# Bidirectional selective-scan block with adaLN modulation and a gated feed-forward network

A Trainium2 kernel in raw Bass, and a series of changes to it. Each change is traced through the code, then its result is given.

The kernel walks the 16 batch rows as a software pipeline of bodies: `pre`, `first`, a device loop of `mid`, `last` and `tail`. Each scanning body runs 128 units, 64 state indices for each of two directions, and every unit has two halves. TensorE spreads the B and C rows into `rows_ps`, ScalarE copies them to the `rows_sp` ring and computes decays, VectorE drives and scans `state`, GpSimd multiplies by the C rows, and TensorE accumulates into `y_ps`. Between these, TensorE, ScalarE and VectorE run `side` steps for the projections, the norms and the feed-forward network of this and neighbouring rows. Counting semaphores order the engines; `of_body` and `Signal` turn a body and a position within it into the count to wait for.

## The inputs

The reference program's inputs, by name, type and shape:

~~~text
L0_attn_x: float32 [16, 512, 256]
L0_attn_ln1_w: float32 [256]
L0_attn_ln1_b: float32 [256]
L0_attn_ln2_w: float32 [256]
L0_attn_ln2_b: float32 [256]
L0_attn_m1_W_in: float32 [1024, 256]
L0_attn_m1_conv_w: float32 [512, 4]
L0_attn_m1_conv_b: float32 [512]
L0_attn_m1_W_xp: float32 [144, 512]
L0_attn_m1_W_dt: float32 [512, 16]
L0_attn_m1_dt_b: float32 [512]
L0_attn_m1_A_log: float32 [512, 64]
L0_attn_m1_D: float32 [512]
L0_attn_m1_W_out: float32 [256, 512]
L0_attn_m2_W_in: float32 [1024, 256]
L0_attn_m2_conv_w: float32 [512, 4]
L0_attn_m2_conv_b: float32 [512]
L0_attn_m2_W_xp: float32 [144, 512]
L0_attn_m2_W_dt: float32 [512, 16]
L0_attn_m2_dt_b: float32 [512]
L0_attn_m2_A_log: float32 [512, 64]
L0_attn_m2_D: float32 [512]
L0_attn_m2_W_out: float32 [256, 512]
L0_ffn_w1_w: float32 [1024, 256]
L0_ffn_w1_s: float32 [1024]
L0_ffn_w2_w: float32 [1024, 256]
L0_ffn_w2_s: float32 [1024]
L0_ffn_h1_w: float32 [1024, 1024]
L0_ffn_h1_s: float32 [1024]
L0_ffn_h2_w: float32 [1024, 1024]
L0_ffn_h2_s: float32 [1024]
L0_ffn_w3_w: float32 [256, 1024]
L0_ffn_w3_s: float32 [256]
L0_c: float32 [16, 256]
L0_wmod: float32 [256, 1536]
~~~

## The kernel

This version passes the check below. Parts that the changes do not touch are left out, as marked.

~~~python
from contextlib import ExitStack
import concourse.bass as bass
from concourse import mybir
F32 = mybir.dt.float32
F32R = mybir.dt.float32r
ALU = mybir.AluOpType
ACT = mybir.ActivationFunctionType
P = 128
BATCH, T, D = 16, 512, 256
E = 2 * D
N = 64
RANK = D // 16
HID = 1024
TAPS = 4
EPS = 1e-5
EC = E // P
DC = D // P
HC = HID // P
TT = T // P
PAD = TAPS - 1
UNITS = 2 * N
HALVES = 2 * UNITS
DECAY_RING, STATE_RING, ROW_RING = 3, 7, 3
KIND_PARTS = {
    "pre": ("next",),
    "first": ("o0", "p1", "next"),
    "mid": ("early", "o0", "late", "p1", "next"),
    "last": ("early", "o0", "late", "p1"),
    "tail": ("early", "late"),
}
SCAN_PARTS = ("first", "mid", "last")
FOLDS = ((50, 0), (90, 0), (94, 1))
P1_AT, X_AT, NEXT_AT = 6, 66, 81
O1_AT, MIX_AT, N_AT, H_AT, O0_AT, G_AT, W_AT = 2, 13, 24, 46, 78, 83, 117
GAP_F, GAP_HG = 8, (4, 4)
GAPS = {"p1": (2, 1, 2), "next": (2, 1, 2)}
def projection_steps(part, s):
    gap_x, gap_d, gap_z = GAPS[part]
    pe = [(s, part, "T0", 1), (s + 1, part, "T1", 1)]
    act = [(s, part, "T0", 1), (s + 1, part, "T1", 1)]
    dve = []
    for m in range(EC):
        pe.append((s + 2 + gap_x * m, part, f"X{m}", 1))
        act.append((s + 2 + gap_x * m, part, f"X{m}", 2))
        dve += [(s + 3 + gap_x * m + i, part, f"conv{m}{i}", 1 + i) for i in range(2)]
    s += 6 + gap_x * (EC - 1)
    act.append((s, part, "xc", 1))
    pe += [(s + 1, part, "BC", 0), (s + 2, part, "BC", 1)]
    act.append((s + 2, part, "BC", 2))
    dve.append((s + 3, part, "BC", 2))
    pe += [(s + 4, part, "L", 0), (s + 5, part, "L", 1)]
    act.append((s + 5, part, "L", 1))
    for m in range(EC):
        pe.append((s + 7 + gap_d * m, part, f"D{m}", 1))
        act.append((s + 7 + gap_d * m, part, f"D{m}", 1))
    s += 8 + gap_d * (EC - 1)
    act += [(s, part, "abs", 1), (s + 1, part, "exp", 1), (s + 2, part, "one", 1)]
# ... lines 58 to 65 left out
def norm_steps(part, name, s):
    dve = [(s, part, name + "_stats", TT), (s + 1, part, name + "_aggr", TT), (s + 3, part, name + "_norm", 4 + TT),
           (s + 5, part, name + "_scale", 1), (s + 6, part, name + "_shift", 1)]
    return [(s + 2, part, name + "_rstd", 2)], dve
# ... lines 70 to 112 left out
PE_P, PE_Q, ACT_SIDE, DVE_SIDE = side_steps()
PE_STEPS = sorted([(*x, "p") for x in PE_P] + [(*x, "q") for x in PE_Q], key=lambda x: x[0])
def chunks():
    order = ([("early", "O1", "O1b")] + [("early", f"F{c}", f"F{4 * c + 3}") for c in range(4)]
             + [("early", f"H{m}", f"H{m}") for m in range(HC)] + [("o0", "O0", "O0b")]
             + [("late", f"G{m}", f"G{m}") for m in range(HC)] + [("late", "W0", "W1"), ("late", "W1", "W1")])
    read = {x[1:3]: x[0] for x in PE_Q}
    return [(0 if i < 2 else read[order[i - 2][0], order[i - 2][2]] + 1, *c) for i, c in enumerate(order)]
CHUNKS = chunks()
class At:
    def __init__(self, b, kind):
        self.b, self.kind = b, kind
    def has(self, part):
        return part in KIND_PARTS[self.kind]
class Signal:
    def __init__(self, sem, steps, by=1):
        self.sem, self.by = sem, by
        self.steps = steps
        self.total = {k: sum(n for _, part, _, n in steps if part in parts) for k, parts in KIND_PARTS.items()}
    def before(self, at):
        t = self.total
        ahead = {"pre": 0, "first": t["pre"], "mid": t["pre"] + t["first"],
                 "last": t["pre"] + t["first"] + (BATCH - 2) * t["mid"]}
        ahead["tail"] = ahead["last"] + t["last"]
        if at.kind == "mid":
            return (at.b - 1) * (t["mid"] * self.by) + ahead["mid"] * self.by
        return ahead[at.kind] * self.by
    def done(self, at, part, name, k=None):
        count = 0
        for _, p, n, ops in self.steps:
            if p not in KIND_PARTS[at.kind]:
                continue
            if (p, n) == (part, name) and ops:
                return self.before(at) + self.by * (count + (ops if k is None else k + 1))
            count += ops
        raise KeyError((part, name))
def adaln_kernel(nc, x, win, wxp, wdt, wout, f1, h1, h2, w3, cols, rows, c_t, wmod, consts, out):
    ctx = ExitStack()
    with ctx:
        def sb(name, shape, dt=F32):
            return ctx.enter_context(nc.sbuf_tensor(name, shape, dt))
        def sem(name):
            return ctx.enter_context(nc.semaphore(name))
        mod_dram = nc.dram_tensor("mod_rows", (BATCH, 6, D), F32, kind="Internal").ap()
        xn_dram = nc.dram_tensor("xn_rows", (BATCH, T, D), F32, kind="Internal").ap()
# ... lines 158 to 187 left out
        xa = sb("xa", [P, TT, D])
        x_t = sb("x_t", [P, DC, T])
        o_sb = sb("o_sb", [P, TT, D])
        xn_q = sb("xn_q", [P, TT, D])
        x_q = sb("x_q", [P, TT, D])
        n_t = xn_q[:].rearrange("p a d -> p (a d)").rearrange("p (k t) -> p k t", k=DC)
        hid1 = sb("hid1", [P, HC, T])
        hid2 = sb("hid2", [P, HC, T])
        stats = sb("stats", [P, 2, TT, 6])
        mv = sb("mv", [P, 2, TT, 2])
        ln_v = sb("ln_v", [P, 2, TT])
        rstd = sb("rstd", [P, 2, TT])
        newton = ln_v
        wdt_sb = [sz[0:RANK, 1, :] for sz in sz_sb]
        dt_low = [sz[0:RANK, 0, :] for sz in sz_sb]
        wmod_sb = hid1[:, 0:6, :].rearrange("p (k a) t -> p k (a t)", k=DC)
        silu_c = xa[:, 0, 0:DC * BATCH].rearrange("p (k b) -> p k b", k=DC)
        mod_sb = hid2[0:BATCH, 0:3, :].rearrange("p a t -> p (a t)")
        mod_a = hid2[0:BATCH, 3:6, :].rearrange("p a t -> p (a t)")
        y_ps = [ctx.enter_context(nc.psum_tensor(f"y_ps{c}", [P, T], F32)) for c in range(EC)]
        rows_ps = ctx.enter_context(nc.psum_tensor("rows_ps", [P, 2, T], F32))
        p_ps = ctx.enter_context(nc.psum_tensor("p_ps", [P, T], F32))
        q_ps = ctx.enter_context(nc.psum_tensor("q_ps", [P, T], F32))
        loaded = sem("loaded")
        setup_act, setup_dve, setup_pe, mod_stored = (sem(n) for n in ("setup_act", "setup_dve", "setup_pe",
                                                                       "mod_stored"))
        passed = sem("passed")
        rows_spread, rows_copied, decayed, driven, scanned, was_read, summed = (
            sem(n) for n in ("rows_spread", "rows_copied", "decayed", "driven", "scanned", "was_read", "summed"))
# ... lines 217 to 229 left out
        def chunk_slot(at, part, name):
            if at.kind == "first":
                return 0
            if at.kind == "tail" and part == "late":
                return 1 - mid_slot[part, name]
            return mid_slot[part, name]
        class ChunkSignal:
            def __init__(self):
                self.sems = [sem("wq_in0"), sem("wq_in1")]
            def counts(self, kind):
                at = At(None, kind)
                n = [0, 0]
                for _, part, name, _ in CHUNKS:
                    if at.has(part):
                        n[chunk_slot(at, part, name)] += 1
                return n
            def loaded(self, at, part, name):
                slot, count = chunk_slot(at, part, name), 0
                for _, p, nm, _ in CHUNKS:
# ... lines 249 to 261 left out
        sums = [q for q in range(HALVES) if q not in folded]
        def of_body(at, per_body, index):
            return at.b * per_body + index
        def read_done(at, kind, q):
            back, q = divmod(q, HALVES)
            return of_body(at, len(reads), back * len(reads) + reads.index((kind, q)) + 1) + 2 * ROW_RING
        def slot_free(at, q):
            last = last_user(q, STATE_RING)
            back, last = divmod(last, HALVES)
            if last in folded:
                return was_read, read_done(at, "fold", last + 2 + back * HALVES)
            return summed, of_body(at, len(sums), back * len(sums) + sums.index(last) + 1) + STATE_RING
        def last_user(q, ring, count=HALVES):
            if q >= ring:
                return q - ring
            return max(r for r in range(count) if r % ring == q) - count
        def chunk_view(at, part, name):
            w = wq_sb[:, chunk_slot(at, part, name), :]
            if name[0] in "OW":
                return w.rearrange("p (k n) -> p k n", k=4)
            if name[0] == "F":
                return w.rearrange("p (m w k n) -> p m w k n", m=2, w=2, k=DC)
            return w.rearrange("p (k n) -> p k n", k=HC)
        def bodies(eng, body):
            body(At(-1, "pre"))
            body(At(0, "first"))
            with eng.Fori(1, BATCH - 1) as b:
                body(At(b, "mid"))
            body(At(BATCH - 1, "last"))
            body(At(BATCH, "tail"))
        def last_unit(at):
            return UNITS if at.kind in SCAN_PARTS else 128
        block = ctx.enter_context(nc.Block())
        @block.sync
        def _(sp):
            sp.sem_inc(out_stored.sem, 16)
            sp.dma_start(cols_sb[:], cols).then_inc(loaded, 16)
            sp.dma_start(rows_sb[:], rows.partition_broadcast(P)).then_inc(loaded, 16)
            sp.dma_start(consts_sb[:], consts).then_inc(loaded, 16)
            sp.dma_start(wxp_sb[:], wxp).then_inc(loaded, 16)
            sp.dma_start(silu_c, c_t).then_inc(loaded, 16)
            sp.dma_start(wmod_sb, wmod).then_inc(loaded, 16)
            sp.wait_ge(setup_dve, 14)
            sp.dma_start(mod_dram.rearrange("b s d -> b (s d)"), mod_sb).then_inc(mod_stored, 16)
            sp.wait_ge(mod_stored, 16)
            def wait(s, value):
                sp.wait_ge(s, value)
                sp.sem_inc(passed, 1)
            def rows_of(t, b):
                return t[bass.ds(b, 1)].rearrange("a (tt p) d -> p (a tt) d", p=P)
            def load_wp(at, part, c):
                d = 1 if part == "p1" else 0
                if c == 0:
                    if at.kind != "pre":
                        wait(pe_p.sem, pe_p.before(at) if part == "p1" else pe_p.done(at, "p1", "Z3"))
                else:
                    wait(pe_p.sem, pe_p.done(at, part, "X3"))
                sp.dma_start(wp_sb[:], win[d, c]).then_inc(wp_in.sem, 16)
            def load_wdt(at, part):
                d = 1 if part == "p1" else 0
                wait(dve_side.sem, dve_side.done(at, part, "conv31"))
                sp.dma_start(wdt_sb[d], wdt[:, d, :]).then_inc(wdt_in.sem, 16)
            def load_chunk(at, i):
                _, part, name, _ = CHUNKS[i]
# ... lines 326 to 334 left out
                src = {"O": lambda: wout[n], "F": lambda: f1[n], "H": lambda: h1[n],
                       "G": lambda: h2[n], "W": lambda: w3[n]}[kind]()
                sp.dma_start(wq_sb[:, slot, :], src).then_inc(wq_in.sems[slot], 16)
            def load_next(at):
                if at.kind != "pre":
                    wait(pe_p.sem, pe_p.done(at, "p1", "T1"))
                    wait(xn_out.sem, xn_out.before(at))
                    wait(dve_side.sem, dve_side.before(at))
                nxt = at.b + 1
                sp.dma_start(xa[:], rows_of(x, nxt)).then_inc(x_in.sem, 16)
                sp.dma_start(mod_p[:], mod_dram[bass.ds(nxt, 1), 0:2, :].rearrange("a s d -> (a s) d")
                             .partition_broadcast(P)).then_inc(modp_in.sem, 16)
            def store_xn(at):
                wait(dve_side.sem, dve_side.done(at, "next", "h_shift"))
                sp.dma_start(rows_of(xn_dram, at.b + 1), xa[:]).then_inc(xn_out.sem, 16)
            def load_previous(at):
                wait(out_stored.sem, out_stored.before(at) + 16)
                wait(xn_out.sem, xn_out.before(at))
                prev = at.b - 1
                sp.dma_start(xn_q[:], rows_of(xn_dram, prev)).then_inc(q_in.sem, 16)
                sp.dma_start(x_q[:], rows_of(x, prev)).then_inc(q_in.sem, 16)
                sp.dma_start(mod_q[:], mod_dram[bass.ds(prev, 1), 2:6, :].rearrange("a s d -> (a s) d")
                             .partition_broadcast(P)).then_inc(q_in.sem, 16)
            def store_out(at):
                wait(dve_side.sem, dve_side.done(at, "late", "W1"))
                sp.dma_start(rows_of(out, at.b - 1), x_q[:]).then_inc(out_stored.sem, 16)
            def body(at):
                if at.has("early"):
                    load_previous(at)
                for unit in range(UNITS):
                    for i, c in enumerate(CHUNKS):
                        if c[0] == unit and at.has(c[1]):
                            load_chunk(at, i)
                    if unit == max(P1_AT - 5, 0) and at.has("p1"):
                        load_wp(at, "p1", 0)
                    if unit == P1_AT + 3 + 3 * GAPS["p1"][0] and at.has("p1"):
                        load_wp(at, "p1", 1)
                    if unit == P1_AT + 5 + 3 * GAPS["p1"][0] and at.has("p1"):
                        load_wdt(at, "p1")
                    if unit == X_AT - 8 and at.has("next"):
                        load_next(at)
                    if unit == NEXT_AT - 5 and at.has("next"):
                        load_wp(at, "next", 0)
                    if unit == NEXT_AT - 1 and at.has("next"):
                        store_xn(at)
                    if unit == NEXT_AT + 3 + 3 * GAPS["next"][0] and at.has("next"):
                        load_wp(at, "next", 1)
                    if unit == NEXT_AT + 5 + 3 * GAPS["next"][0] and at.has("next"):
                        load_wdt(at, "next")
                    if unit == W_AT + 8 and at.has("late"):
                        store_out(at)
# ... lines 386 to 389 left out
        def _(pe):
# ... lines 391 to 453 left out
            def network(at, part, name, quarter):
# ... lines 455 to 484 left out
                elif kind in "HG":
                    m, src = int(n), (hid1 if kind == "H" else hid2)
                    if quarter == 0:
                        if m == 0 and kind == "H":
                            pe.wait_ge(dve_side.sem, dve_side.done(at, part, "glu3"))
                        if m == 0 and kind == "G":
                            pe.wait_ge(act_side.sem, act_side.done(at, "early", "gelu1"))
                        pe.wait_ge(wq_in.sems[chunk_slot(at, part, name)], wq_in.loaded(at, part, name))
                    w = chunk_view(at, part, name)
                    for k in range(2 * quarter, 2 * quarter + 2):
                        mm = pe.matmul(q_ps[:], w[:, k, :], src[:, k, :], start=(k == 0), stop=(k == HC - 1))
                else:
                    i = int(n)
                    if i == 0 and quarter == 0:
                        pe.wait_ge(act_side.sem, act_side.done(at, part, "gelu3"))
                        for name in ("W0", "W1"):
                            pe.wait_ge(wq_in.sems[chunk_slot(at, part, name)], wq_in.loaded(at, part, name))
                    ws = [chunk_view(at, part, "W0"), chunk_view(at, part, "W1")]
                    r, tt = quarter // 2, 2 * i + quarter // 2
# ... lines 504 to 506 left out
                return mm
            def side(at, unit):
                for s, part, name, n, stream in PE_STEPS:
                    if s != unit or not at.has(part):
                        continue
                    first = min(x[0] for x in PE_STEPS if x[1:3] == (part, name))
                    mm = (project if stream == "p" else network)(at, part, name, s - first)
                    if n:
                        mm.then_inc((pe_p if stream == "p" else pe_q).sem, 1)
            def spread(at, unit):
                d, n = unit // N, unit % N
                if n == 0:
                    if d:
                        pe.wait_ge(dve_side.sem, dve_side.done(at, "p1", "BC"))
                    else:
                        pe.wait_ge(dve_side.sem, dve_side.before(at))
                pe.wait_ge(rows_copied, of_body(at, UNITS, unit) + 1)
                w = onehot[:, n:n + 1].to_broadcast([P, P])
                pe.matmul(rows_ps[:, 0, :], w, b_parts[d][:], start=True, stop=True)
                pe.matmul(rows_ps[:, 1, :], w, c_parts[d][:], start=True, stop=True).then_inc(rows_spread, 1)
            def accumulate(at, q):
                at_q = q % HALVES
                if at_q in folded:
                    return
                unit, h = at_q // 2, at_q % 2
                d, n = unit // N, unit % N
                if n == 0 and h == 0:
                    if d:
                        pe.wait_ge(dve_side.sem, dve_side.done(at, "o0", "Y0", EC - 1))
                    elif at.kind != "first":
                        pe.wait_ge(dve_side.sem, dve_side.done(at, "early", "Y1", EC - 1))
                pe.wait_ge(was_read, read_done(at, "fold" if at_q - 2 in folded else "read", q))
                for j in range(2):
                    mm = pe.matmul(y_ps[2 * h + j][:], ident, state[:, at_q % STATE_RING, j, :],
                                   start=(n == 0), stop=(n == N - 1))
                mm.then_inc(summed, 1)
            def body(at):
                scans = at.kind in SCAN_PARTS
                if scans:
                    spread(at, 0)
                    spread(at, 1)
                for unit in range(UNITS):
                    behind = (2 * unit - 2, 2 * unit - 1) if unit or at.kind in ("mid", "last", "tail") else ()
                    if unit == 0:
                        for q in behind:
                            accumulate(at, q)
                    if scans and unit + 2 < UNITS:
                        spread(at, unit + 2)
                    side(at, unit)
                    if scans and unit:
                        for q in behind:
                            accumulate(at, q)
            bodies(pe, body)
        @block.scalar
        def _(act):
            act.sem_inc(rows_copied, 1)
            act.wait_ge(loaded, 16 * 6)
            act.activation(silu_c, silu_c, ACT.Silu).then_inc(setup_act, 1)
            act.activation(onehot[:], consts_sb[:, 2 * P:2 * P + N], ACT.Copy).then_inc(setup_act, 1)
            act.activation(a_neg, a_neg, ACT.Exp).then_inc(setup_act, 1)
            act.wait_ge(setup_act, 3)
            act.activation(a_neg, a_neg, ACT.Copy, scale=-1.0).then_inc(setup_act, 1)
            act.wait_ge(setup_act, 4)
            act.wait_ge(setup_dve, 14)
            def side(at, unit):
                for s, part, name, _ in ACT_SIDE:
                    if s == unit and at.has(part):
                        step(at, part, name)
            def step(at, part, name):
                done = act_side.sem
                def after_pe(signal):
                    act.wait_ge(signal.sem, signal.done(at, part, name))
                if name.endswith("rstd"):
                    i = 0 if part == "next" else 1
                    act.wait_ge(dve_side.sem, dve_side.done(at, part, name[0] + "_aggr"))
                    act.activation(ln_v[:, i, :], mv[:, i, :, 1], ACT.Ln, bias=eps[:]).then_inc(done, 1)
                    act.wait_ge(done, act_side.done(at, part, name, 0))
                    act.activation(rstd[:, i, :], ln_v[:, i, :], ACT.Exp, scale=-0.5).then_inc(done, 1)
                elif part in ("p1", "next"):
                    d = 1 if part == "p1" else 0
                    kind, m = name[0], (int(name[1]) if name[1:].isdigit() else 0)
                    if kind == "T":
                        after_pe(pe_p)
                        act.activation(x_t[:, m, :], p_ps[:], ACT.Copy).then_inc(done, 1)
                    elif kind == "X":
                        after_pe(pe_p)
                        if m == 0 and at.kind != "pre":
                            act.wait_ge(driven, of_body(at, HALVES, 0 if d else 2 * N) + 1)
                            if d == 0:
                                act.wait_ge(pe_q.sem, pe_q.done(at, "o0", "O0b"))
                            elif at.kind != "first":
                                act.wait_ge(pe_q.sem, pe_q.done(at, "early", "O1b"))
                        act.activation(u_sb[d][:, m, :], p_ps[:], ACT.Copy).then_inc(done, 1)
                        act.wait_ge(done, act_side.done(at, part, name, 0))
                        act.activation(xc_sb[d][:, m, :], u_pad[d][:, m, 0:T], ACT.Identity, bias=conv_b[:, d, m:m + 1],
                                       scale=taps[:, d, m, 0:1]).then_inc(done, 1)
                    elif name == "xc":
                        act.wait_ge(dve_side.sem, dve_side.done(at, part, "conv31"))
                        act.activation(xc_sb[d][:], xc_sb[d][:], ACT.Silu).then_inc(done, 1)
                    elif name == "BC":
                        after_pe(pe_p)
                        if at.kind != "pre" and not (d and at.kind == "first"):
                            act.wait_ge(rows_spread, of_body(at, UNITS, 0 if d else N))
                        act.activation(b_parts[d][0:N, :], p_ps[0:N, :], ACT.Copy).then_inc(done, 1)
                        act.activation(c_parts[d][N:P, :], p_ps[N:P, :], ACT.Copy).then_inc(done, 1)
                    elif name == "L":
                        after_pe(pe_p)
                        act.activation(dt_low[d], p_ps[0:RANK, :], ACT.Copy).then_inc(done, 1)
                    elif kind == "D":
                        after_pe(pe_p)
                        if m == 0 and at.kind != "pre" and not (d and at.kind == "first"):
                            act.wait_ge(decayed, of_body(at, HALVES, 0 if d else 2 * N))
                        act.activation(dt_sb[d][:, m, :], p_ps[:], ACT.Identity, bias=dt_b[:, d, m:m + 1]).then_inc(done, 1)
                    elif name == "abs":
                        act.wait_ge(done, act_side.done(at, part, "D3"))
                        act.wait_ge(dve_side.sem, dve_side.done(at, part, "conv31"))
                        act.activation(u_sb[d], dt_sb[d][:], ACT.Abs).then_inc(done, 1)
                    elif name == "exp":
                        act.wait_ge(done, act_side.done(at, part, "abs"))
                        act.activation(u_sb[d], u_sb[d], ACT.Exp, scale=-1.0).then_inc(done, 1)
                    elif name == "one":
                        act.wait_ge(done, act_side.done(at, part, "exp"))
                        act.activation(sz_sb[d][:], u_sb[d], ACT.Identity, bias=one[:]).then_inc(done, 1)
                    elif name == "ln":
                        act.wait_ge(dve_side.sem, dve_side.done(at, part, "rest"))
# ... lines 632 to 637 left out
                    else:
                        act.wait_ge(done, act_side.done(at, part, "Z3"))
                        act.activation(sz_sb[d][:], sz_sb[d][:], ACT.Silu).then_inc(done, 1)
                elif name[0] == "N":
                    after_pe(pe_q)
                    act.activation(n_t[:, int(name[1]), :], q_ps[:], ACT.Copy).then_inc(done, 1)
                elif name[0] == "F":
                    after_pe(pe_q)
                    j = int(name[1:])
                    act.activation((hid2 if j % 2 else hid1)[:, j // 2, :], q_ps[:], ACT.Identity,
                                   scale=scales[:, j % 2, j // 2:j // 2 + 1]).then_inc(done, 1)
                elif name in ("silu0", "silu1"):
                    i = int(name[4])
                    act.wait_ge(done, act_side.done(at, part, f"F{HC * (i + 1) - 1}"))
                    h = hid1[:, 4 * i:4 * i + 4, :]
                    act.activation(h, h, ACT.Silu).then_inc(done, 1)
                elif name[0] in "HG":
                    after_pe(pe_q)
# ... lines 656 to 658 left out
                    act.activation((hid2 if s == 2 else hid1)[:, m, :], q_ps[:], ACT.Identity,
                                   scale=scales[:, s, m:m + 1]).then_inc(done, 1)
                elif name.startswith("gelu"):
                    i = int(name[4])
                    act.wait_ge(done, act_side.done(at, part, f"{'HG'[i // 2]}{4 * (i % 2) + 3}"))
                    h = (hid2 if i < 2 else hid1)[:, 4 * (i % 2):4 * (i % 2) + 4, :]
                    act.activation(h, h, ACT.Gelu).then_inc(done, 1)
                else:
                    after_pe(pe_q)
                    i = "ab".index(name[2])
                    if i == 0 and at.kind != "first":
                        act.wait_ge(pe_q.sem, pe_q.done(at, "early", "N1"))
                    act.activation(o_sb[:, 2 * i:2 * i + 2, :], q_ps[:].rearrange("p (a n) -> p a n", a=2),
                                   ACT.Copy).then_inc(done, 1)
            def copy_rows(at, unit):
                act.wait_ge(rows_spread, of_body(at, UNITS, unit + 1))
                act.wait_ge(was_read, read_done(at, "read", 2 * last_user(unit, ROW_RING, UNITS) + 1))
                act.activation(rows_sp[:, unit % ROW_RING], rows_ps[:], ACT.Copy).then_inc(rows_copied, 1)
            def decays(at, unit):
                d, n = unit // N, unit % N
                if n == 0:
                    if d:
                        act.wait_ge(dve_side.sem, dve_side.done(at, "p1", "dt"))
                    else:
                        act.wait_ge(dve_side.sem, dve_side.before(at))
                for h in range(2):
                    q = 2 * unit + h
                    act.wait_ge(scanned, of_body(at, HALVES, last_user(q, DECAY_RING) + 1) + DECAY_RING)
                    for j in range(2):
                        c = 2 * h + j
                        ins = act.activation(decay[:, q % DECAY_RING, j, 1:T], dt_sb[d][:, c, 1:T], ACT.Exp,
                                             scale=a_neg[:, d, c, n:n + 1])
                    ins.then_inc(decayed, 1)
            def body(at):
                scans = at.kind in SCAN_PARTS
                if scans:
                    copy_rows(at, 0)
                for unit in range(UNITS):
                    if scans:
                        decays(at, unit)
                        if unit + 1 < UNITS:
                            copy_rows(at, unit + 1)
                    if unit:
                        side(at, unit - 1)
                side(at, UNITS - 1)
            bodies(act, body)
        @block.vector
        def _(dve):
            made = [0]
            def setup(ins):
                made[0] += 1
                ins.then_inc(setup_dve, 1)
                dve.wait_ge(setup_dve, made[0])
            dve.sem_inc(scanned, DECAY_RING)
            dve.sem_inc(driven, 1)
            setup(dve.memset(eps[:], EPS))
            setup(dve.memset(one[:], 1.0))
            setup(dve.memset(decay[:, :, :, 0:1], 0.0))
            for u in u_pad:
                setup(dve.memset(u[:, :, 0:PAD], 0.0))
            dve.wait_ge(loaded, 16 * 6)
            dve.wait_ge(setup_pe, 1)
            seg = mod_sb.rearrange("p (s d) -> p s d", s=6)
# ... lines 722 to 730 left out
            setup(dve.scalar_tensor_tensor(g, g, -1.0, ga, ALU.add, ALU.mult))
            def side(at, unit):
                for s, part, name, n in DVE_SIDE:
                    if s == unit and at.has(part):
                        step(at, part, name, n)
            def step(at, part, name, n_ops):
                k = [0]
                def emit(ins, settle=False):
                    ins.then_inc(dve_side.sem, 1)
                    k[0] += 1
                    if settle:
                        dve.wait_ge(dve_side.sem, dve_side.done(at, part, name, k[0] - 1))
                def over_tiles(row):
                    return row.unsqueeze(1).to_broadcast([P, TT, D])
                if name in ("Y0", "Y1"):
                    d = int(name[1])
                    dve.wait_ge(summed, of_body(at, len(sums), sums.index(2 * N) if d == 0 else 0) + STATE_RING)
                    for c in range(EC):
                        emit(dve.scalar_tensor_tensor(xc_sb[d][:, c, :], xc_sb[d][:, c, :], d_skip[:, d, c:c + 1],
                                                      y_ps[c][:], ALU.mult, ALU.add), c == EC - 1)
                elif name.startswith("gate"):
                    d = int(name[4])
                    dve.wait_ge(act_side.sem, act_side.before(at))
                    dst = u_sb[d] if d == 0 else u_pad[d][:, :, PAD + T - 1:PAD - 1:-1]
                    emit(dve.tensor_tensor(dst, xc_sb[d][:], sz_sb[d][:], ALU.mult))
# ... lines 756 to 760 left out
                elif name[1:2] == "_":
# ... lines 762 to 775 left out
                    elif name[2:] == "norm":
                        dve.wait_ge(act_side.sem, act_side.done(at, part, kind + "_rstd"))
                        v, r, t = mv[:, i, :, 1], rstd[:, i, :], newton[:, i, :]
                        emit(dve.scalar_tensor_tensor(t, v, EPS, r, ALU.add, ALU.mult), True)
# ... lines 780 to 798 left out
                elif name.startswith("glu"):
                    i = int(name[3])
                    dve.wait_ge(act_side.sem, act_side.done(at, part, f"silu{i // 2}"))
                    h = slice(2 * i, 2 * i + 2)
                    emit(dve.tensor_tensor(hid1[:, h, :], hid1[:, h, :], hid2[:, h, :], ALU.mult))
                elif name == "gb":
                    emit(dve.tensor_tensor(mod_q[:, 3, :], mod_q[:, 3, :], w3s, ALU.mult), True)
                elif name in ("W0", "W1"):
                    i = int(name[1])
                    dve.wait_ge(pe_q.sem, pe_q.done(at, part, name))
                    tmp = hid2[:, i, :].rearrange("p (a n) -> p a n", a=2)
                    emit(dve.tensor_tensor(tmp, q_ps[:].rearrange("p (a n) -> p a n", a=2),
                                           mod_q[:, 3, :].unsqueeze(1).to_broadcast([P, 2, D]), ALU.mult), True)
                    dst = x_q[:, 2 * i:2 * i + 2, :]
                    emit(dve.tensor_tensor(dst, dst, tmp, ALU.add))
                else:
                    d = 1 if part == "p1" else 0
                    if name.startswith("conv"):
                        m, last = int(name[4]), int(name[5])
                        if not last:
                            dve.wait_ge(act_side.sem, act_side.done(at, part, f"X{m}"))
                        dst = xc_sb[d][:, m, :]
                        for i in ((2, 3) if last else (1,)):
                            emit(dve.scalar_tensor_tensor(dst, u_pad[d][:, m, i:i + T], taps[:, d, m, i:i + 1], dst,
                                                          ALU.mult, ALU.add), i < TAPS - 1)
                    elif name == "BC":
                        dve.wait_ge(act_side.sem, act_side.done(at, part, name))
                        for rows_at, to, parts in ((0, N, b_parts[d]), (N, 0, c_parts[d])):
                            emit(dve.tensor_tensor(parts[to:to + N, :], p_ps[rows_at:rows_at + N, :],
                                                   parts[rows_at:rows_at + N, :].bitcast(F32), ALU.subtract))
                    elif name == "rest":
                        dve.wait_ge(act_side.sem, act_side.done(at, part, "one"))
                        emit(dve.scalar_tensor_tensor(u_sb[d], sz_sb[d][:], 1.0, u_sb[d], ALU.subtract, ALU.subtract),
                             True)
                    elif name == "log1p":
                        dve.wait_ge(act_side.sem, act_side.done(at, part, "ln"))
                        emit(dve.tensor_tensor(sz_sb[d][:], sz_sb[d][:], u_sb[d], ALU.subtract), True)
                    elif name == "dt":
# ... lines 837 to 841 left out
            def drive(at, q):
                unit, h = q // 2, q % 2
                d = unit // N
                if q == 0:
                    dve.wait_ge(dve_side.sem, dve_side.before(at))
                elif q == 2 * N:
                    dve.wait_ge(dve_side.sem, dve_side.done(at, "p1", "u"))
                if h == 0:
                    dve.wait_ge(rows_copied, of_body(at, UNITS, unit + 1) + 1)
                dve.wait_ge(*slot_free(at, q))
                dve.tensor_tensor(state[:, q % STATE_RING], u_sb[d][:, 2 * h:2 * h + 2, :],
                                  rows_sp[:, unit % ROW_RING, 0, :].unsqueeze(1).to_broadcast([P, 2, T]), ALU.mult).then_inc(driven, 1)
            def scan(at, q):
                dve.wait_ge(decayed, of_body(at, HALVES, q + 1))
                dve.wait_ge(driven, of_body(at, HALVES, q + 1) + 1)
                flat = state[:, q % STATE_RING].rearrange("p j t -> p (j t)")
                dve.tensor_tensor_scan(flat, decay[:, q % DECAY_RING].rearrange("p j t -> p (j t)"), flat, 0.0,
                                       ALU.mult, ALU.add).then_inc(scanned, 1)
            def body(at):
                scans = at.kind in SCAN_PARTS
                if scans:
                    drive(at, 0)
                for unit in range(UNITS):
                    if scans:
                        for q in (2 * unit, 2 * unit + 1):
                            if q + 1 < HALVES:
                                drive(at, q + 1)
                            scan(at, q)
                    side(at, unit)
            bodies(dve, body)
        @block.gpsimd
        def _(pool):
            pool.sem_inc(was_read, 2 * ROW_RING)
            def body(at):
                if at.kind not in SCAN_PARTS:
                    return
                for kind, q in reads:
                    unit = q // 2
                    slot, before = state[:, q % STATE_RING], state[:, (q - 2) % STATE_RING]
                    if kind == "fold":
                        pool.wait_ge(was_read, read_done(at, "read", q))
                        pool.tensor_tensor(slot, slot, before, ALU.add).then_inc(was_read, 1)
                        continue
                    pool.wait_ge(scanned, of_body(at, HALVES, q + 1) + DECAY_RING)
                    if q % 2 == 0:
                        pool.wait_ge(rows_copied, of_body(at, UNITS, unit + 1) + 1)
                    pool.tensor_tensor(slot, slot, rows_sp[:, unit % ROW_RING, 1, :].unsqueeze(1).to_broadcast([P, 2, T]),
                                       ALU.mult).then_inc(was_read, 1)
            bodies(pool, body)
_ORDER = ["x", "win", "wxp", "wdt", "wout", "f1", "h1", "h2", "w3", "cols", "rows", "c_t", "wmod", "consts"]
def kernel(**inputs):
# ... lines 893 to 922 left out
    for name in _ORDER:
        a = np.ascontiguousarray(arrays[name])
        data[f"in_{name}"] = a
        args.append(nc.dram_tensor(f"in_{name}", a.shape, mybir.dt.from_np(a.dtype), kind="ExternalInput").ap())
    out = nc.dram_tensor("out", (BATCH, T, D), F32, kind="ExternalOutput").ap()
# ... lines 928 to 931 left out
~~~

## The check

Each version is built for the chip and then run in the instruction-level simulator with its race detector on. The run must end, and the outputs must be finite and agree with the reference within bounds. A version can fail by a data race (a PSUM bank conflict among them), a semaphore race, a deadlock, NaN or inf, wrong values, a read of memory that it has not written, or a refusal by the build. The simulator fills memory that was never written with NaN and refuses most reads of bytes that still belong to an earlier tile.

## Change 1, to the kernel above

~~~diff
--- before.py
+++ after.py
@@ -41,8 +41,8 @@
     dve = []
     for m in range(EC):
         pe.append((s + 2 + gap_x * m, part, f"X{m}", 1))
-        act.append((s + 2 + gap_x * m, part, f"X{m}", 2))
-        dve += [(s + 3 + gap_x * m + i, part, f"conv{m}{i}", 1 + i) for i in range(2)]
+        act.append((s + 2 + gap_x * m, part, f"X{m}", 1))
+        dve += [(s + 3 + gap_x * m + i, part, f"conv{m}{i}", TAPS // 2) for i in range(2)]
     s += 6 + gap_x * (EC - 1)
     act.append((s, part, "xc", 1))
     pe += [(s + 1, part, "BC", 0), (s + 2, part, "BC", 1)]
@@ -561,7 +561,7 @@
         def _(act):
             act.sem_inc(rows_copied, 1)
             act.wait_ge(loaded, 16 * 6)
-            act.activation(silu_c, silu_c, ACT.Silu).then_inc(setup_act, 1)
+            act.activation(silu_c[:], silu_c[:], ACT.Silu).then_inc(setup_act, 1)
             act.activation(onehot[:], consts_sb[:, 2 * P:2 * P + N], ACT.Copy).then_inc(setup_act, 1)
             act.activation(a_neg, a_neg, ACT.Exp).then_inc(setup_act, 1)
             act.wait_ge(setup_act, 3)
@@ -597,9 +597,6 @@
                             elif at.kind != "first":
                                 act.wait_ge(pe_q.sem, pe_q.done(at, "early", "O1b"))
                         act.activation(u_sb[d][:, m, :], p_ps[:], ACT.Copy).then_inc(done, 1)
-                        act.wait_ge(done, act_side.done(at, part, name, 0))
-                        act.activation(xc_sb[d][:, m, :], u_pad[d][:, m, 0:T], ACT.Identity, bias=conv_b[:, d, m:m + 1],
-                                       scale=taps[:, d, m, 0:1]).then_inc(done, 1)
                     elif name == "xc":
                         act.wait_ge(dve_side.sem, dve_side.done(at, part, "conv31"))
                         act.activation(xc_sb[d][:], xc_sb[d][:], ACT.Silu).then_inc(done, 1)
@@ -814,13 +811,16 @@
                 else:
                     d = 1 if part == "p1" else 0
                     if name.startswith("conv"):
-                        m, last = int(name[4]), int(name[5])
-                        if not last:
+                        m, half = int(name[4]), int(name[5])
+                        if half == 0:
                             dve.wait_ge(act_side.sem, act_side.done(at, part, f"X{m}"))
                         dst = xc_sb[d][:, m, :]
-                        for i in ((2, 3) if last else (1,)):
-                            emit(dve.scalar_tensor_tensor(dst, u_pad[d][:, m, i:i + T], taps[:, d, m, i:i + 1], dst,
-                                                          ALU.mult, ALU.add), i < TAPS - 1)
+                        for i in range(2 * half, 2 * half + 2):
+                            src, w = u_pad[d][:, m, i:i + T], taps[:, d, m, i:i + 1]
+                            if i == 0:
+                                emit(dve.tensor_scalar(dst, src, w, conv_b[:, d, m:m + 1], ALU.mult, ALU.add), True)
+                            else:
+                                emit(dve.scalar_tensor_tensor(dst, src, w, dst, ALU.mult, ALU.add), i < TAPS - 1)
                     elif name == "BC":
                         dve.wait_ge(act_side.sem, act_side.done(at, part, name))
                         for rows_at, to, parts in ((0, N, b_parts[d]), (N, 0, c_parts[d])):
~~~

The change moves the first convolution tap and its bias from a ScalarE activation to a VectorE `tensor_scalar`, resizes the step counts to match, and writes `silu_c[:]` for `silu_c`. Two things are to be checked: whether the counts in `projection_steps` equal the increments that `X` and `conv` steps make, and whether `xc_sb` and `u_pad` accesses stay ordered across engines.

ScalarE's `X` branch now holds one activation, the Copy from `p_ps`, with one increment; its step entry carries 1. Each conv step runs `for i in range(2 * half, 2 * half + 2):` with one `emit` per trip, so two increments against `TAPS // 2`, which is 2. Taps 0 and 1 fall in half 0, taps 2 and 3 in half 1. The totals behind `before` and `done` match. `silu_c[:]` names the whole view.

Half 0 waits for `act_side.done(at, part, f"X{m}")`, so the Copy has filled the row that the taps read. That Copy waited for TensorE's `X{m}`, and matmuls complete in program order, so earlier projections' reads of `xc_sb` are over before tap 0 overwrites it.

The Trainium skill's page "VectorE: DVE Perf Modes" says that the DRAIN does not make a read after a write on that engine safe, and that a semaphore does. Tap 0 settles through `True`, taps 1 and 2 through `i < TAPS - 1`. Tap 3 is followed by ScalarE's `xc` and `abs`, and both wait for `conv31` before they overwrite `xc_sb` and `u_sb`.

Verdict: it passes the check.

Result: the version passed the check.

## Change 2, on top of change 1

This one passes the check and is taken as given; a later change starts from it.

~~~diff
--- before.py
+++ after.py
@@ -561,7 +561,7 @@
         def _(act):
             act.sem_inc(rows_copied, 1)
             act.wait_ge(loaded, 16 * 6)
-            act.activation(silu_c[:], silu_c[:], ACT.Silu).then_inc(setup_act, 1)
+            act.activation(silu_c, silu_c, ACT.Silu).then_inc(setup_act, 1)
             act.activation(onehot[:], consts_sb[:, 2 * P:2 * P + N], ACT.Copy).then_inc(setup_act, 1)
             act.activation(a_neg, a_neg, ACT.Exp).then_inc(setup_act, 1)
             act.wait_ge(setup_act, 3)
~~~

## Change 3, to the kernel above

~~~diff
--- before.py
+++ after.py
@@ -20,7 +20,7 @@
 PAD = TAPS - 1
 UNITS = 2 * N
 HALVES = 2 * UNITS
-DECAY_RING, STATE_RING, ROW_RING = 3, 7, 3
+DECAY_RING, STATE_RING, ROW_RING = 3, 7, 2
 KIND_PARTS = {
     "pre": ("next",),
     "first": ("o0", "p1", "next"),
~~~

The change reduces `ROW_RING` from three to two and leaves the one-unit lookahead of `copy_rows` and the two-unit lookahead of `spread` as they are. Two things are to be checked: whether `copy_rows(at, unit + 1)` can always get its `was_read` count without needing later ScalarE work, and whether that count, including across bodies, covers all reads of the `rows_sp` slot by `drive` and GpSimd.

ScalarE's iteration u runs `decays(at, u)`, `copy_rows(at, u + 1)`, then `side(at, u - 1)`. With a ring of 2, copy u+1 needs the GpSimd read of half 2u-1. Its scan stands in VectorE's unit u-1, behind `drive(2u)`. Those need copy u and the decays of unit u-1, both issued in ScalarE's iteration u-1 or before. VectorE's `side(u-2)`, ahead of them, has its ScalarE counterpart in iteration u-1, and `decays(at, u)` already waits for scan 2u-2 behind it. `drive(2u)` reuses the state slot of half 2u-7, accumulated in TensorE's unit u-3 behind spread u-1, which needs copy u-2; a folded half is freed instead by GpSimd's fold of half 2u-5, scanned in VectorE's unit u-3. Spread u+1 is issued in TensorE's unit u-1 and needs copy u. No later ScalarE work is required.

Unit u and unit u-2 share a slot. The read of half 2(u-2)+1 waits for `scanned` through that half, and that scan waits for `driven` through it, so `drive` has finished too. Across bodies `last_user` returns -2 and -1 for units 0 and 1, giving halves 253 and 255, units 126 and 127, with matching parity. In the first body `pool.sem_inc(was_read, 2 * ROW_RING)` supplies 4, enough for both.

Verdict: it passes the check.

Result: the version passed the check.

## Change 4, on top of change 2

~~~diff
--- before.py
+++ after.py
@@ -544,7 +544,6 @@
                 scans = at.kind in SCAN_PARTS
                 if scans:
                     spread(at, 0)
-                    spread(at, 1)
                 for unit in range(UNITS):
                     behind = (2 * unit - 2, 2 * unit - 1) if unit or at.kind in ("mid", "last", "tail") else ()
                     if unit == 0:
~~~

The change removes the call `spread(at, 1)` before the TensorE unit loop and leaves the call `spread(at, unit + 2)` inside the loop. Two things are to be checked: whether every unit of a scanning body is spread exactly once and in order, and whether the `rows_spread` and `rows_copied` counts awaited by `copy_rows` and `spread` can all be reached.

Before the loop TensorE now calls only `spread(at, 0)`, and the loop calls `spread(at, unit + 2)`, which covers units 2 to 127. Unit 1 is never spread: a body makes 127 spreads, while `of_body` counts with `UNITS`, 128.

Take the first scanning body, `at.b` 0. `rows_copied` starts at 1 from `act.sem_inc(rows_copied, 1)`. `spread(at, 0)` needs 1 and raises `rows_spread` to 1; `copy_rows(at, 0)` needs that 1 and raises `rows_copied` to 2. In unit 0 TensorE reaches `spread(at, 2)`, which waits for `rows_copied` at 2+1 = 3. ScalarE passes `decays(at, 0)` and reaches `copy_rows(at, 1)`, which waits for `rows_spread` at 2. Only the parked spread can bring `rows_spread` to 2, and only the parked copy can bring `rows_copied` to 3.

The other engines cannot help. VectorE runs `drive` 0, `drive` 1 and `scan` 0, then `drive` 2 wants `rows_copied` at 3. `scanned` stays at 3+1 = 4, and GpSimd's read of half 1 wants 5. The circle is closed and the kernel stops.

Verdict: it deadlocks.

Result: the version deadlocked.

~~~text
DeadlockException: Deadlock detected!
simulate(): machine quiescent with 41 timeline(s) still parked — deadlock:
  core 0 I-11665: parked on SemWait { wait: SyncWait { sync_type: semaphore, id: 107, ant_name: Some("rows_copied"), wait_mode: sem_ge_imm, wait_value: Some(3), wait_reg: None }, receive_overhead_ns: 11 }
  core 0 I-18068: parked on SemWait { wait: SyncWait { sync_type: semaphore, id: 110, ant_name: Some("scanned"), wait_mode: sem_ge_imm, wait_value: Some(5), wait_reg: None }, receive_overhead_ns: 35 }
  core 0 I-18070: parked on DeviceAcquire { device: Engine { engine: Pool, component: WAIT_STAGE }, role: OTHER, parts: DeviceParts { mask: 65535, mode: 0 } }
  core 0 I-572: parked on DeviceAcquire { device: Engine { engine: PE, component: WAIT_STAGE }, role: OTHER, parts: DeviceParts { mask: 65535, mode: 0 } }
[cut]
~~~
